# A change to a kernel

A Trainium2 kernel in raw Bass. Each change is traced through the code before it is run; then its result is given, and at the end why.

## The inputs

From the reference program:

~~~python
kernel_name = 'mk_hybrid_d1_jaxref_r8_1ef91c'
~~~

The reference program's inputs, by name, type and shape:

~~~text
L0_attn_a_x: float32 [4, 1024, 128]
L0_attn_a_Wq: float32 [128, 128]
L0_attn_a_Wk: float32 [128, 128]
L0_attn_a_Wv: float32 [128, 128]
L0_attn_a_lambda_params: float32 [4]
L0_attn_a_g1: float32 [128]
L0_attn_a_g2: float32 [8]
L0_attn_a_g3: float32 [128]
L0_attn_a_W1: float32 [128, 128]
L0_attn_a_W2: float32 [128, 128]
L0_attn_b_w_qkv: float32 [384, 128]
L0_attn_b_w_out: float32 [128, 128]
L0_attn_b_b_out: float32 [128]
L0_ffn_gate_w: float32 [32, 128]
L0_ffn_gate_up_w: float32 [32, 128, 128]
L0_ffn_down_w: float32 [32, 128, 64]
~~~

## The kernel

This version passes the check below. Parts that the changes do not touch are left out, as marked.

~~~python
from contextlib import ExitStack
import numpy as np
import concourse.bass as bass
from concourse import mybir
F32 = mybir.dt.float32
F32R = mybir.dt.float32r
BF16 = mybir.dt.bfloat16
I32 = mybir.dt.int32
ALU = mybir.AluOpType
ACT = mybir.ActivationFunctionType
AX_X = mybir.AxisListType.X
P = 128
ROWS, SEQ, D = 4, 1024, 128
T = 4
GT = T * P
G = SEQ // GT
TILES = SEQ // P
# ... lines 18 to 25 left out
QB = 32
WIN = 64
KW = WIN + QB
HG = P // QB
NB = P // QB
NEG = -3.0e38
TAKEN = -2.9e38
LN_EPS = 1e-5
RSQRT_MAGIC = float(0x5F3759DF)
RMS_EPS = float(np.finfo(np.float32).eps)
LAMBDA_INIT = 0.8 - 0.6 * float(np.exp(-0.3 * 0))
KV_SCALE = 1.0 / float(np.sqrt(D // 2))
Q_SCALE = 1.0 / float(np.sqrt(HD))
DEEP = 3
LAG = 3
WORK = 4
# ... lines 42 to 48 stand in the diff
IN_SIDE = ("x_turn", "qkv", "attnT", "mlp1", "mlp2", "moe_turn", "route", "weighT", "y_back",
           "seq_turn", "keys", "queries", "values", "proj")
TURN_OF = {"x_stats": "x_turn", "m_stats": "moe_turn", "s_stats": "seq_turn"}
def ahead(*steps):
    return [(name, n, 1) for name, n in steps]
def own(*steps):
    return [(name, n, 0) for name, n in steps]
def back(*steps):
    return [(name, n, -1) for name, n in steps]
PLAN = {
    "first": {
        0: back(("m_stats", 2), ("m_rstd", 2)) + own(("h_sq1", 1)),
        1: own(("h_red1", 1)),
        2: own(("h_newton1", 1)),
        3: back(("proj", 1)) + own(("h_newton2", 1), ("h_rg", 1)),
# ... lines 64 to 76 left out
    "second": {
        0: own(("mlp2", 1)) + ahead(("expo", 0)),
        1: own(("m_stats", 1), ("m_rstd", 1)) + ahead(("elu", 0), ("attend", 0)),
# ... lines 80 to 94 left out
    "third": {
# ... lines 96 to 98 left out
        3: ahead(("x_turn", 1), ("h_newton1", 0)) + back(("m_stats", 3), ("m_rstd", 3)),
# ... lines 100 to 112 left out
    "fourth": {
        0: ahead(("mlp2", 0), ("elu", 1), ("attend", 4)),
        1: ahead(("m_stats", 0), ("m_rstd", 0), ("qscale", 1)),
# ... lines 116 to 130 left out
    "attn": {
        8: back(("y_back", 3)),
        26: own(("proj", 0)),
# ... lines 134 to 136 left out
SPECIAL = {
    (0, "first"): {
# ... lines 139 to 142 left out
        4: own(("mlp2", 1), ("m_stats", 1), ("m_rstd", 1)) + ahead(("wterm", 0), ("attend", 1)),
# ... lines 144 to 155 left out
    (0, "third"): {
# ... lines 157 to 171 left out
        15: own(("values", 0)) + ahead(("m_stats", 0), ("m_rstd", 0)),
    },
    (0, "attn"): {
# ... lines 175 to 189 left out
        26: own(("proj", 0)),
    },
    (1, "first"): {
        0: back(("m_stats", 2), ("m_rstd", 2)) + own(("kvsum", 6)),
        1: own(("wterm", 6)),
        2: own(("wred", 6)),
        3: back(("proj", 1)) + own(("kvsum", 7)),
# ... lines 197 to 209 left out
    (1, "second"): {
# ... lines 211 to 214 left out
        4: own(("m_stats", 1), ("m_rstd", 1)),
# ... lines 216 to 226 left out
    (1, "third"): {
# ... lines 228 to 230 left out
        3: own(("keys", 0)) + ahead(("x_apply", 1), ("h_red1", 0)) + back(("m_stats", 3), ("m_rstd", 3)),
# ... lines 232 to 236 left out
        9: back(("route", 3), ("r_sum", 3)) + ahead(("h_gain", 0)),
        10: back(("top", 3)) + ahead(("qkv", 4), ("h_sum", 0), ("x_add", 0)),
        11: back(("weigh", 3)) + ahead(("qkv", 5)),
        12: back(("comb", 3)) + ahead(("attnT", 0)),
        13: back(("cnorm", 3)) + ahead(("qkv", 6)),
        14: back(("weighT", 3)) + ahead(("mlp1", 0)),
        15: ahead(("qkv", 7), ("expo", 1)),
    },
    (1, "fourth"): {
        **PLAN["fourth"],
        3: own(("queries", 0)) + ahead(("wterm", 4), ("attend", 5), ("wred", 4)),
# ... lines 248 to 255 stand in the diff
        22: own(("route", 2)),
        23: own(("r_sum", 2), ("top", 2), ("weigh", 2)),
        24: own(("comb", 2), ("cnorm", 2)),
        25: own(("weighT", 2)),
    },
    (ROWS, "second"): {
        2: back(("proj", 1), ("m_stats", 3), ("m_rstd", 3)),
        4: back(("m_apply", 3)),
        6: back(("moe_turn", 3), ("z_hi", 3)),
        7: back(("z_lo", 3)),
        8: back(("route", 3), ("r_sum", 3)),
# ... lines 267 to 276 left out
AHEAD = own(
# ... lines 278 to 285 left out
    ("kvsum", 5), ("wterm", 5), ("attend", 6), ("mlp2", 0), ("m_stats", 0), ("attend", 7), ("wred", 5),
    ("m_rstd", 0)) + ahead(("x_stats", 0), ("x_rstd", 0)) + own(
# ... lines 288 to 317 left out
def slots_of(place):
    return range(HOOKS * TILES + 3) if place == "attn" else range(CH)
def every_step():
    for name, n, row in AHEAD:
# ... lines 322 to 328 left out
SIDE_AT = {step: k for k, step in enumerate([step for step in ORDER if step[1] in IN_SIDE])}
NORMS = [step for step in ORDER if step[1] in TURN_OF]
NORM_AT = {(row, name[0], n): k for k, (row, name, n) in enumerate(NORMS)}
TURN_AT = [SIDE_AT[row, TURN_OF[name], n] for row, name, n in NORMS]
def hybrid_block(nc, x, wqkv_a, lam, g1, g2, g3, w1, w2, wqkv_b, wout, bout, wgate, wg, wu, wd, out):
    x_rows = x.rearrange("(r t p) d -> r p t d", r=ROWS, p=P)
    out_rows = out.rearrange("(r t p) d -> r p t d", r=ROWS, p=P)
    with ExitStack() as ctx:
        def sb(name, shape, dt=F32):
            return ctx.enter_context(nc.sbuf_tensor(name, shape, dt))
        def sem(name):
            return ctx.enter_context(nc.semaphore(name))
# ... lines 341 to 352 left out
        ident, same_query = sb("ident", [P, P]), sb("same_query", [P, HG, QB], BF16)
        ones_row, ones_col, minus_half = sb("ones_row", [1, P]), sb("ones_col", [P, 1]), sb("minus_half", [P, 1])
        head_bits, head_mask = sb("head_bits", [P, HG, HG]), sb("head_mask", [P, HG])
        q_mask = sb("q_mask", [P, HG])
        window = sb("window", [P, 2, NB, KW], BF16)
        x_buf, xs = sb("x_buf", [P, 2, TILES, D]), sb("xs", [P, TILES, D])
# ... lines 359 to 378 left out
        comb, combT = sb("comb", [P, T, NE]), sb("combT", [NE, 2, GT])
        comb_dram = nc.dram_tensor("comb_dram", (DEEP, NE, GT), F32, kind="Internal").ap()
        spread_w = sb("spread_w", [P, 2, EACH, GT])
        work = sb("work", [P, WORK, GT])
        yT = sb("yT", [P, GT])
        seqT, keysT = sb("seqT", [P, WIN + SEQ]), sb("keysT", [P, WIN + SEQ])
        qm = sb("qm", [P, G, NB * T, HG, QB])
        vals = sb("vals", [KW, 2, 2 * NB, D])
        v_tok = sb("v_tok", [P, T, D])
        v_dram = nc.dram_tensor("v_dram", (WIN + SEQ, D), F32, kind="Internal").ap()
        neg_max, prob_sum, prob_inv = (sb(n, [P, 2, NB * HG]) for n in ("neg_max", "prob_sum", "prob_inv"))
# ... lines 390 to 396 stand in the diff
        attn_a_loaded, small_loaded, down_loaded = sem("attn_a_loaded"), sem("small_loaded"), sem("down_loaded")
        gate_loaded, up_loaded = sem("gate_loaded"), sem("up_loaded")
        pool_const, ident_ready, masks_ready = sem("pool_const"), sem("ident_ready"), sem("masks_ready")
        lam_step, qkv_w_ready, bits_ready, head_mask_ready = (
            sem("lam_step"), sem("qkv_w_ready"), sem("bits_ready"), sem("head_mask_ready"))
        hi_ready, router_ready = sem("hi_ready"), sem("router_ready")
        gate_lo_ready, up_lo_ready = sem("gate_lo_ready"), sem("up_lo_ready")
        vector_step, pool_step = sem("vector_step"), sem("pool_step")
        side_ready, side_taken = sem("side_ready"), sem("side_taken")
        stats_ready, rstd_ready, z_ready = sem("stats_ready"), sem("rstd_ready"), sem("z_ready")
        qkv_ready, relu_ready, exp_ready, elu_ready, q_ready = (
            sem("qkv_ready"), sem("relu_ready"), sem("exp_ready"), sem("elu_ready"), sem("q_ready"))
        kv_terms_ready, kv_summed, w_terms_ready, attn_summed = (
            sem("kv_terms_ready"), sem("kv_summed"), sem("w_terms_ready"), sem("attn_summed"))
        squared, tok_summed, head_gain, head_scaled = (
            sem("squared"), sem("tok_summed"), sem("head_gain"), sem("head_scaled"))
        head_rms_ready, tok_rms_ready, gain_ready = sem("head_rms_ready"), sem("tok_rms_ready"), sem("gain_ready")
        attn_ready, attn_added, attn_a_done = sem("attn_ready"), sem("attn_added"), sem("attn_a_done")
        zhi_ready, logits_ready, top_ready, expd_ready = (
            sem("zhi_ready"), sem("logits_ready"), sem("top_ready"), sem("expd_ready"))
        comb_ready, comb_normed, combT_ready, combT_sent = (
            sem("comb_ready"), sem("comb_normed"), sem("combT_ready"), sem("combT_sent"))
        spread_loaded = sem("spread_loaded_even"), sem("spread_loaded_odd")
        gate_ready, up_ready = sem("gate_ready"), sem("up_ready")
        silu_ready, gated_ready, hid_gated = sem("silu_ready"), sem("gated_ready"), sem("hid_gated")
# ... lines 422 to 432 stand in the diff
        small_loads = [(qkv_b_w[:], wqkv_b), (out_w[:], wout), (bout_row[:], bout.rearrange("(a n) -> a n", a=1))]
        def wait(engine, semaphore, count):
            if count > 0:
                engine.wait_ge(semaphore, count)
        def chunk(row, f, s):
            return STAGE_AT[row, f] * CH + s
        def group(row, g):
            return row * G + g
        def tile(row, i):
            return row * TILES + i
        def x_of(row):
# ... lines 444 to 446 left out
        def attn_before(row, f):
            k = STAGE_AT[row, f]
            return STREAM_PERIOD[k] - 1 if k in STARTS and k else None
        def stream_end(row):
            return sum(period <= row for period in STREAM_PERIOD)
        def position(row, f, s):
            k = STAGE_AT[row, f]
            return (k - max(start for start in STARTS if start <= k)) * CH + s
        def rings_of(row, f):
            return RINGS[CH * STREAM_PERIOD.count(STREAM_PERIOD[STAGE_AT[row, f]])]
        def ring_of(row, f, s):
            return rings_of(row, f)[position(row, f, s)]
        def chunk_there(row, f, s):
            pos, rings = position(row, f, s), rings_of(row, f)
# ... lines 461 to 469 stand in the diff
                    steps[name](of_row, n)
        def run_ahead(steps, first=0):
            for name, n, row in AHEAD[first:]:
                if name in steps:
                    steps[name](row, n)
        block = ctx.enter_context(nc.Block())
        @block.sync
        def _(sp):
            def load_rows(row, g):
                if row >= 2:
                    sp.wait_ge(attn_b_done, group(row - 2, g) + 1)
# ... lines 481 to 483 left out
            for dst, src in attn_a_loads:
                sp.dma_start(dst, src).then_inc(attn_a_loaded, 16)
# ... lines 486 to 488 left out
            for dst, src in small_loads:
                sp.dma_start(dst, src).then_inc(small_loaded, 16)
            def send_weights(fg):
                sp.wait_ge(combT_ready, fg + 1)
                for loaded in spread_loaded:
                    wait(sp, loaded, 16 * QUARTERS * (fg - 2))
                sp.dma_start(comb_dram[fg % DEEP], combT[:, fg % 2]).then_inc(combT_sent, 16)
                sp.wait_ge(combT_sent, 16 * (fg + 1))
            def spread_quarter(fg, q):
                k = fg * QUARTERS + q
                wait(sp, hid_gated, (k - 1) * EACH)
# ... lines 500 to 502 left out
                for e in range(2):
                    sp.dma_start(spread_w[ED * e:ED * (e + 1), q % 2],
                                 of_pair[e, EACH * q:EACH * (q + 1)].unsqueeze(0).broadcast_to([ED, EACH, GT]))\
                      .then_inc(spread_loaded[q % 2], 16)
            def send_values(row, g):
                sp.wait_ge(values_ready, group(row, g) + 1)
                if g == 0:
                    for loaded in vals_loaded:
                        wait(sp, loaded, 16 * row * G)
# ... lines 512 to 514 left out
            def load_windows(row, pair):
                wait(sp, mix_ready, tile(row, 2 * pair) - 2)
                windows = bass.AP(v_dram.tensor, 2 * P * pair * D, [[D, KW], [QB * D, 2 * NB], [1, D]])
# ... lines 518 to 563 left out
        def _(pool):
            consts, steps_done = [0], [0]
            def const(ins):
                consts[0] += 1
                ins.then_inc(pool_const, 1)
                pool.wait_ge(pool_const, consts[0])
            def step(ins):
                steps_done[0] += 1
                ins.then_inc(pool_step, 1)
                pool.wait_ge(pool_step, steps_done[0])
# ... lines 574 to 587 left out
            def mask_identity():
                const(pool.memset(same_query[:], 0.0))
                for j in range(HG):
                    const(pool.affine_select(out=same_query[:], in_=same_query[:], compare_op=ALU.not_equal, fill=1.0,
                                             base=-QB * j, pattern=[[0, HG], [-1, QB]], channel_multiplier=1))
                const(pool.memset(head_bits[:], 1.0))
                const(pool.affine_select(out=head_bits[:], in_=head_bits[:], compare_op=ALU.is_ge, fill=0.0, base=0,
                                         pattern=[[-HG * HD, HG], [-HD, HG]], channel_multiplier=1))
                pool.affine_select(out=head_bits[:], in_=head_bits[:], compare_op=ALU.is_ge, fill=0.0,
                                   base=HD - 1, pattern=[[HG * HD, HG], [HD, HG]],
                                   channel_multiplier=-1).then_inc(bits_ready, 1)
                const(pool.memset(window[:], 0.0))
            def mask_rows(groups):
                for j in groups:
                    rows = window[QB * j:QB * (j + 1)]
                    const(pool.affine_select(out=rows, in_=rows, compare_op=ALU.is_gt, fill=NEG, base=0,
                                             pattern=[[0, 2], [0, NB], [1, KW]], channel_multiplier=-1))
                    const(pool.affine_select(out=rows, in_=rows, compare_op=ALU.is_ge, fill=NEG, base=WIN,
                                             pattern=[[0, 2], [0, NB], [-1, KW]], channel_multiplier=1))
            def mask_first():
                mask_rows((0,))
            def mask_rest():
                pool.wait_ge(kv_terms_ready, T)
                mask_rows(range(1, HG))
                for b in range(WIN // QB):
                    const(pool.memset(window[:, 0, b, 0:WIN - QB * b], NEG))
                const(pool.memset(vals[0:WIN, 0, 0], 0.0))
                pool.memset(keysT[:, 0:WIN], 0.0).then_inc(masks_ready, 1)
            def norm_rstd(row, kind, n):
# ... lines 617 to 620 left out
                if kind == "x":
                    step(pool.tensor_scalar(var_eps[:], var, 1.0 + RMS_EPS, RMS_EPS * LN_EPS, ALU.mult, ALU.add))
                else:
                    step(pool.tensor_scalar(var_eps[:], var, LN_EPS, None, ALU.add))
                step(pool.tensor_tensor(rstd[:, ring], var_eps[:], minus_half[:].broadcast_to(var_eps.shape), ALU.pow))
                step(pool.tensor_tensor(mean_rstd[:], mean, rstd[:, ring], ALU.mult))
                pool.tensor_scalar(shift[:, ring], mean_rstd[:], -1.0, None, ALU.mult).then_inc(rstd_ready, 1)
            def attend(row, i):
                pool.wait_ge(elu_ready, group(row, i // T) + 1)
                wait(pool, kv_summed, tile(row, i) - 1)
                k = elu[:, i % T, D:2 * D].rearrange("p (e h) -> p e h", e=HD)
                v = qkv[:, i % T, 2 * D:3 * D].rearrange("p (d h) -> p d h", d=HD)
                pool.tensor_tensor(
                    kv_terms[:, i % 2].rearrange("p (e d h) -> p e d h", e=HD, d=HD),
                    k.unsqueeze(2).broadcast_to([P, HD, HD, H]),
                    v.unsqueeze(1).broadcast_to([P, HD, HD, H]), ALU.mult).then_inc(kv_terms_ready, 1)
            def h_rg(row, g):
                pool.wait_ge(head_rms_ready, group(row, g) + 1)
                pool.tensor_tensor(gain[:].rearrange("p t (h d) -> p (t h) d", d=HD),
                                   head_rms[:].unsqueeze(2).broadcast_to([P, T * H, HD]),
                                   g2_row[:].unsqueeze(1).broadcast_to([P, T * H, HD]),
                                   ALU.mult).then_inc(head_gain, 1)
            def h_pow2(row, g):
                pool.wait_ge(tok_summed, group(row, g) + 1)
                step(pool.tensor_scalar(tok_ms[:], tok_ms[:], 1.0 / D, RMS_EPS, ALU.mult, ALU.add))
                pool.tensor_tensor(tok_rms[:], tok_ms[:], minus_half[:].broadcast_to(tok_rms.shape), ALU.pow).then_inc(tok_rms_ready, 1)
            def x_add(row, g):
                pool.wait_ge(attn_ready, group(row, g) + 1)
                x = x_of(row)[:, T * g:T * g + T]
                pool.tensor_tensor(x, x, attn_sum[:], ALU.add).then_inc(attn_added, 1)
            steps = {"w_lo": w_lo, "masks": masks, "attend": attend, "h_rg": h_rg, "h_pow2": h_pow2, "x_add": x_add,
                     "x_rstd": lambda row, n: norm_rstd(row, "x", n), "m_rstd": lambda row, n: norm_rstd(row, "m", n),
                     "s_rstd": lambda row, n: norm_rstd(row, "s", n)}
            run_ahead(steps)
            def hidden(row, f, s):
                n = chunk(row, f, s)
                if s % EACH == 0:
                    k = n // EACH
                    pool.wait_ge(spread_loaded[k % 2], 32 * (k // 2 + 1))
                pool.wait_ge(gated_ready, n + 1)
                pool.tensor_tensor(work[:, n % WORK], work[:, n % WORK],
                                   spread_w[:, n // EACH % 2, s % EACH], ALU.mult).then_inc(hid_gated, 1)
            def normalise(row, i, half):
                count = 2 * tile(row, i) + half + 1
                pool.wait_ge(inv_ready, count)
                part = slice(half * HALF_BLOCKS, (half + 1) * HALF_BLOCKS)
# ... lines 667 to 672 stand in the diff
                        hidden(row, f, s)
                        run_steps(steps, period, place, s)
                else:
                    for i in range(TILES):
                        normalise(row, i, 0)
# ... lines 678 to 684 stand in the diff
        def _(act):
            def lam_step_exp(row, n):
                act.wait_ge(lam_step, 1)
                act.activation(lam_exp[:], lam_prod[:], ACT.Exp).then_inc(lam_step, 1)
            def side_product(row, name, n):
                act.wait_ge(side_ready, SIDE_AT[row, name, n] + 1)
            def copy_side(dst, row, name, n):
                side_product(row, name, n)
                act.activation(dst, side, ACT.Copy).then_inc(side_taken, 1)
            def norm_apply(row, kind, n):
                k = NORM_AT[row, kind, n]
# ... lines 696 to 705 left out
            def qkv_step(row, i):
                side_product(row, "qkv", i)
                wait(act, attn_summed, tile(row, i) - T + 1)
                wait(act, kv_terms_ready, tile(row, i) - T + 1)
                act.activation(qkv[:, i % T], side[:, 0:3 * D], ACT.Copy)
# ... lines 711 to 714 left out
            def qscale(row, g):
                act.wait_ge(elu_ready, group(row, g) + 1)
                q = elu[:, :, 0:D].rearrange("p t (h e) -> p t h e", e=HD)
                act.activation(q[:, :, :, 0:HALF], q[:, :, :, 0:HALF], ACT.Copy, scale=KV_SCALE)
                act.activation(q[:, :, :, HALF:], q[:, :, :, HALF:], ACT.Copy,
# ... lines 720 to 737 left out
            def z_hi_step(row, f):
                side_product(row, "moe_turn", f)
                act.activation(z_hi[:, STAGE_AT[row, f] % DEEP], side, ACT.Copy).then_inc(zhi_ready, 1)
# ... lines 741 to 745 left out
            def cnorm(row, f):
                act.wait_ge(comb_ready, STAGE_AT[row, f] + 1)
                for t in range(T):
                    a = act.activation(comb[:, t], comb[:, t], ACT.Copy, scale=top_inv[:, t:t + 1])
                a.then_inc(comb_normed, 1)
            def weighT(row, f):
                fg = STAGE_AT[row, f]
                side_product(row, "weighT", f)
                wait(act, combT_sent, 16 * (fg - 1))
                act.activation(combT[:, fg % 2], side[0:NE, :], ACT.Copy).then_inc(combT_ready, 1)
# ... lines 756 to 761 left out
            def queries(row, g):
# ... lines 763 to 765 left out
                for j in range(HG):
                    a = act.activation(qm[:, g, :, j, :], side.rearrange("p (b q) -> p b q", q=QB),
                                       ACT.Copy, scale=q_mask[:, j:j + 1])
                a.then_inc(side_taken, 1)
            def values(row, g):
                side_product(row, "values", g)
                wait(act, values_sent, 16 * (group(row, g) + 1) if group(row, g) else 0)
                act.activation(v_tok[:].rearrange("p t d -> p (t d)"), side, ACT.Copy).then_inc(values_ready, 1)
                act.wait_ge(values_ready, group(row, g) + 1)
                act.sem_inc(side_taken, 1)
            def silu(row, f, s):
                n = chunk(row, f, s)
                act.wait_ge(gate_ready, n + 1)
                wait(act, down_done, n - WORK + 1)
                act.activation(work[:, n % WORK], bank[GATE_BANKS[ring_of(row, f, s)]], ACT.Silu).then_inc(silu_ready, 1)
# ... lines 781 to 785 left out
                     "lam": lam_step_exp, "lead": lambda row, n: silu(row, 0, n)}
            run_ahead(steps)
            def y_copy(fg):
                act.wait_ge(down_done, (fg + 1) * CH)
                act.activation(yT[:], bank[Y_BANK], ACT.Copy).then_inc(y_copied, 1)
            def exponentials(row, i, hg):
                act.wait_ge(max_ready, tile(row, i) * HG + hg + 1)
                wait(act, probsT_ready, (tile(row, i) - 1) * NB)
                wait(act, inv_ready, 2 * (tile(row, i) - 1))
                for b in range(NB):
                    m = hg * NB + b
# ... lines 797 to 807 stand in the diff
                        if s == LAG and not starts_stream(row, f):
                            y_copy(STAGE_AT[row, f] - 1)
                        if s >= (FIRST if period == 0 else 1) or not starts_stream(row, f):
                            silu(row, f, s)
                        run_steps(steps, period, place, s)
                else:
                    exponentials(row, 0, 0)
# ... lines 815 to 822 stand in the diff
                        run_steps(steps, period, place, HOOKS * i)
                        if i + 1 < TILES:
                            exponentials(row, i + 1, 0)
                        run_steps(steps, period, place, HOOKS * i + 1)
                        if i + 1 < TILES:
                            exponentials(row, i + 1, 1)
# ... lines 829 to 835 stand in the diff
        @block.vector
        def _(dve):
            steps_done = [0]
            def step(ins):
                steps_done[0] += 1
                ins.then_inc(vector_step, 1)
                dve.wait_ge(vector_step, steps_done[0])
            def norm_stats(row, kind, n):
                k = NORM_AT[row, kind, n]
                src = xs if kind == "m" and n >= G else x_of(row)
                if kind == "x":
# ... lines 847 to 851 left out
                else:
                    dve.wait_ge(attn_b_done, group(row, n - G) + 1)
                wait(dve, stats_ready, k)
                wait(dve, z_ready, k - NORM_RING + 1)
                for t in range(T):
                    ins = dve.bn_stats(stats[:, t], src[:, T * (n % G) + t])
                step(ins)
                for t in range(T):
                    ins = dve.bn_aggr(moments[:, k % NORM_RING, t], stats[:, t])
                ins.then_inc(stats_ready, 1)
            def lam_step_coef(row, n):
                dve.wait_ge(lam_step, 2)
                step(dve.tensor_tensor(lam_diff[:], lam_exp[:, 0:1], lam_exp[:, 1:2], ALU.subtract))
                step(dve.tensor_scalar(lam_coef[:], lam_diff[:], LAMBDA_INIT, -KV_SCALE, ALU.add, ALU.mult))
            def elu_step(row, g):
                dve.wait_ge(exp_ready, group(row, g) + 1)
                dve.scalar_tensor_tensor(out=elu[:], in0=elu[:], scalar=-1.0, in1=qkv[:, :, 0:2 * D], op0=ALU.add,
                                         op1=ALU.max).then_inc(elu_ready, 1)
            def kvsum(row, i):
                dve.wait_ge(kv_terms_ready, tile(row, i) + 1)
                wait(dve, w_terms_ready, tile(row, i))
                dve.tensor_reduce(kv[:].rearrange("p (d e) -> p e d", e=HD),
                                  kv_terms[:, i % 2].rearrange("p (e d h) -> p e d h", e=HD, d=HD), AX_X,
                                  ALU.add).then_inc(kv_summed, 1)
# ... lines 876 to 884 left out
            def wterm(row, i):
                dve.wait_ge(q_ready, group(row, i // T) + 1)
                dve.wait_ge(kv_summed, tile(row, i) + 1)
                wait(dve, attn_summed, tile(row, i))
                q = elu[:, i % T, 0:D].rearrange("p (h e) -> p h e", e=HD)
                kv_by_d = kv[:].rearrange("p (d e) -> p d e", e=HD)
                dve.tensor_tensor(w_terms[:].rearrange("p (h d e) -> p h d e", h=H, d=HD),
                                  q.unsqueeze(2).broadcast_to([P, H, HD, HD]),
                                  kv_by_d.unsqueeze(1).broadcast_to([P, H, HD, HD]), ALU.mult).then_inc(w_terms_ready, 1)
            def wred(row, i):
                dve.wait_ge(w_terms_ready, tile(row, i) + 1)
                dve.tensor_reduce(attn[:, i // T, i % T], w_terms[:].rearrange("p (c e) -> p c e", e=HD), AX_X,
                                  ALU.add).then_inc(attn_summed, 1)
            def h_red1(row, g):
                dve.wait_ge(squared, 2 * group(row, g) + 1)
                step(dve.tensor_reduce(head_ms[:], squares[:].rearrange("p t (h d) -> p (t h) d", d=HD), AX_X,
                                       ALU.add))
            def newton_round():
                step(dve.tensor_tensor(newton[:], head_rms[:], head_rms[:], ALU.mult))
                step(dve.scalar_tensor_tensor(out=newton[:], in0=newton[:], scalar=-0.5, in1=head_ms[:],
                                              op0=ALU.mult, op1=ALU.mult))
                return dve.scalar_tensor_tensor(out=head_rms[:], in0=newton[:], scalar=1.5, in1=head_rms[:],
                                                op0=ALU.add, op1=ALU.mult)
            def h_newton1(row, g):
                wait(dve, head_gain, group(row, g))
                step(dve.tensor_scalar(head_ms[:], head_ms[:], 1.0 / HD, RMS_EPS, ALU.mult, ALU.add))
                step(dve.tensor_single_scalar(newton[:].bitcast(I32), head_ms[:].bitcast(I32), 1, ALU.arith_shift_right))
                step(dve.tensor_scalar(head_rms[:].bitcast(I32), newton[:].bitcast(I32), -1.0, RSQRT_MAGIC, ALU.mult,
                                       ALU.add))
                step(newton_round())
            def h_newton2(row, g):
                step(newton_round())
                newton_round().then_inc(head_rms_ready, 1)
            def h_scale(row, g):
                dve.wait_ge(head_gain, group(row, g) + 1)
                dve.tensor_tensor(attn[:, g], attn[:, g], gain[:], ALU.mult).then_inc(head_scaled, 1)
            def h_red2(row, g):
                dve.wait_ge(squared, 2 * group(row, g) + 2)
                dve.tensor_reduce(tok_ms[:], squares[:], AX_X, ALU.add).then_inc(tok_summed, 1)
            def h_sum(row, g):
                dve.wait_ge(gain_ready, group(row, g) + 1)
                wait(dve, attn_a_done, group(row, g))
                dve.tensor_tensor(attn_sum[:], attn[:, g], gain[:], ALU.mult).then_inc(attn_ready, 1)
            def add_side(dst, src, g, row, name, n, done, count):
                dve.wait_ge(side_ready, SIDE_AT[row, name, n] + 1)
                flat = "p t d -> p (t d)"
                dve.tensor_tensor(dst[:, T * g:T * g + T].rearrange(flat), src[:, T * g:T * g + T].rearrange(flat),
                                  side, ALU.add).then_inc(done, 1)
# ... lines 933 to 941 left out
            def r_sum(row, f):
# ... lines 943 to 947 left out
                dve.tensor_tensor(logits[:], logits[:], parts[:, :, 1], ALU.add).then_inc(logits_ready, 1)
                dve.wait_ge(logits_ready, 2 * fg + 2)
                dve.sem_inc(side_taken, 1)
            def top_step(row, f):
                fg = STAGE_AT[row, f]
                dve.wait_ge(logits_ready, 2 * fg + 2)
                for t in range(T):
                    ins = dve.max(top[:, t], logits[:, t])
                step(ins)
                dve.tensor_scalar(neg_top[:], top[:, :, 0], -1.0, None, ALU.mult).then_inc(top_ready, 1)
                for t in range(T):
                    ins = dve.match_replace(replaced[:, t], top[:, t], logits[:, t], NEG)
                step(ins)
            def comb_step(row, f):
# ... lines 962 to 965 left out
                step(dve.scalar_tensor_tensor(out=comb[:], in0=replaced[:], scalar=TAKEN, in1=expd[:],
                                              op0=ALU.is_lt, op1=ALU.mult))
                step(dve.tensor_reduce(top_sum[:], comb[:], AX_X, ALU.add))
# ... lines 969 to 972 left out
            def proj(row, g):
                wait(dve, x_stored[g], 16 * row)
                add_side(xs, x_of(row), g, row, "proj", g, attn_b_done, group(row, g) + 1)
            def gated(row, f, s):
# ... lines 977 to 979 left out
                dve.tensor_tensor(work[:, n % WORK], work[:, n % WORK], bank[UP_BANKS[ring_of(row, f, s)]],
                                  ALU.mult).then_inc(gated_ready, 1)
            steps = {"x_stats": lambda row, n: norm_stats(row, "x", n), "m_stats": lambda row, n: norm_stats(row, "m", n),
                     "s_stats": lambda row, n: norm_stats(row, "s", n), "lam": lam_step_coef, "elu": elu_step, "w_hi": w_hi, "w_lo": w_lo, "kvsum": kvsum, "wterm": wterm, "wred": wred,
                     "h_red1": h_red1, "h_newton1": h_newton1, "h_newton2": h_newton2, "h_scale": h_scale, "h_red2": h_red2, "h_sum": h_sum, "mlp2": mlp2,
                     "z_lo": z_lo_step, "r_sum": r_sum, "top": top_step, "comb": comb_step, "y_back": y_back, "proj": proj, "lead": lambda row, n: gated(row, 0, n)}
            norm_stats(0, "x", 0)
            dve.wait_ge(attn_a_loaded, 16 * len(attn_a_loads))
            dve.tensor_scalar(qkv_a_w[:], qkv_a_w[:], g1_col[:, 0:1], None, ALU.mult).then_inc(qkv_w_ready, 1)
            dve.tensor_tensor(lam_prod[:], lam_row[:, 0:4:2], lam_row[:, 1:4:2], ALU.mult).then_inc(lam_step, 1)
            step(dve.tensor_copy(router_hl[:, 0], router_w[:]))
            dve.tensor_tensor(router_hl[:, 1], router_w[:], router_hl[:, 0], ALU.subtract).then_inc(router_ready, 1)
            step(dve.tensor_scalar(g2_row[:], g2_row[:], 1.0 - LAMBDA_INIT, None, ALU.mult))
            run_ahead(steps, 2)
            dve.wait_ge(bits_ready, 1)
            dve.tensor_reduce(head_mask[:], head_bits[:].rearrange("p g j -> p j g"), AX_X, ALU.add)\
               .then_inc(head_mask_ready, 1)
            dve.wait_ge(head_mask_ready, 1)
            dve.tensor_scalar(q_mask[:], head_mask[:], Q_SCALE, None, ALU.mult).then_inc(head_mask_ready, 1)
            def maxima(row, i, pair):
                for hg in pair:
                    dve.wait_ge(scores_ready, tile(row, i) * HG + hg + 1)
                    wait(dve, probs_ready, (tile(row, i) - 2) * HG + hg + 1)
                    dve.tensor_reduce(neg_max[:, i % 2, hg * NB:(hg + 1) * NB],
                                      bank[hg][:, 0:NB * KW].rearrange("p (b k) -> p b k", k=KW),
                                      AX_X, ALU.max, negate=True).then_inc(max_ready, 1)
            def invert(row, i, half):
                dve.wait_ge(probs_ready, tile(row, i) * HG + HG // 2 * (half + 1))
                wait(dve, probs_normed, 2 * (tile(row, i) - 2) + half + 1)
                part = slice(half * HALF_BLOCKS, (half + 1) * HALF_BLOCKS)
                dve.reciprocal(prob_inv[:, i % 2, part], prob_sum[:, i % 2, part]).then_inc(inv_ready, 1)
            def turned(row, i, blocks):
                wait(dve, mix_ready, tile(row, i))
# ... lines 1013 to 1031 stand in the diff
                        if s == CH - 1 and STAGE_AT[row, f] in ENDS:
                            maxima(ENDS[STAGE_AT[row, f]], 0, (0, 1))
                        if s >= (FIRST if period == 0 else 1) or not starts_stream(row, f):
                            gated(row, f, s)
                        run_steps(steps, period, place, s)
                else:
                    for i in range(TILES):
# ... lines 1039 to 1048 stand in the diff
                        invert(row, i, 1)
                        if i:
# ... lines 1051 to 1063 stand in the diff
            def side_free(row, name, n):
                wait(pe, side_taken, SIDE_AT[row, name, n])
            def turn(row, kind, n, name):
                pe.wait_ge(z_ready, NORM_AT[row, kind, n] + 1)
                side_free(row, name, n)
                for t in range(T):
                    mm = pe.transpose(side[:, P * t:P * (t + 1)], z[:, NORM_AT[row, kind, n] % NORM_RING, t], ident[:])
                mm.then_inc(side_ready, 1)
            def qkv_step(row, i):
                side_free(row, "qkv", i)
                t = i % T
                pe.matmul(side[:, 0:3 * D], zT[:, P * t:P * (t + 1)], qkv_a_w[:],
# ... lines 1076 to 1130 left out
            def proj(row, g):
                side_free(row, "proj", g)
                pe.wait_ge(mix_picked, tile(row, T * g + T))
                pe.matmul(side.rearrange("p (t d) -> p t d", d=D), ones_row[:],
                          bout_row[:].unsqueeze(1).broadcast_to([1, T, D]), start=True, stop=False,
                          skip_group_check=True)
                for t in range(T):
                    mm = pe.matmul(side[:, P * t:P * (t + 1)], mixT[:, T * g + t], out_w[:], start=False,
                                   stop=(t == T - 1), skip_group_check=True)
                mm.then_inc(side_ready, 1)
            def gate_up(row, f, s):
                n, ring_of_chunk = chunk(row, f, s), ring_of(row, f, s)
                there, after = chunk_there(row, f, s), attn_before(row, f)
# ... lines 1144 to 1149 left out
                for w_hi, w_lo, banks, freed, ready in ((gate_hi, gate_lo, GATE_BANKS, silu_ready, gate_ready),
# ... lines 1151 to 1153 left out
                    elif after is not None and banks[ring_of_chunk] < HG:
                        pe.wait_ge(probs_ready, tile(after, TILES - 1) * HG + banks[ring_of_chunk] + 1)
                    elif after is not None:
                        for b in (NB - 2, NB - 1):
                            pe.wait_ge(*copied_of(after, TILES - 1, b))
                    dst = bank[banks[ring_of_chunk]]
                    pe.matmul(dst, w_hi[:, cols], h, start=True, stop=False)
                    pe.matmul(dst, w_hi[:, cols], l, start=False, stop=False)
                    pe.matmul(dst, w_lo[:, cols], h, start=False, stop=True).then_inc(ready, 1)
            steps = {"x_turn": lambda row, n: turn(row, "x", n, "x_turn"),
# ... lines 1164 to 1166 left out
                     "queries": queries, "values": values, "proj": proj,
                     "early": lambda row, n: gate_up(row, 0, n)}
            pe.wait_ge(ident_ready, 1)
            pe.wait_ge(attn_a_loaded, 16 * len(attn_a_loads))
            pe.wait_ge(qkv_w_ready, 1)
            pe.wait_ge(router_ready, 1)
            run_ahead(steps)
            pe.wait_ge(down_loaded, 16)
            def down(n):
                (row, f), c = STREAM[n // CH], n % CH
                pe.wait_ge(hid_gated, n + 1)
# ... lines 1178 to 1184 stand in the diff
                if i % T == 0:
                    pe.wait_ge(side_taken, SIDE_AT[row, "queries", i // T] + 1)
                if i == 0:
                    free = stream_end(row) * CH - 2 + pair[0] // 2
                    pe.wait_ge(silu_ready, free)
                    pe.wait_ge(gated_ready, free)
                for hg in pair:
                    if i:
                        pe.wait_ge(probs_ready, (tile(row, i) - 1) * HG + hg + 1)
                    feats = slice(QB * hg, QB * (hg + 1))
                    pe.matmul(bank[hg][:, 0:NB * KW], same_query[feats].rearrange("p j q -> p (j q)"),
                              window[feats, min(i, 1)].rearrange("p b k -> p (b k)"), start=True, stop=False,
                              tile_position=(QB * hg, 0), skip_group_check=True)
                for b in range(NB):
                    first = P * i + QB * b
                    for hg in pair:
                        feats = slice(QB * hg, QB * (hg + 1))
                        mm = pe.matmul(bank[hg][:, KW * b:KW * (b + 1)],
                                       qm[feats, i // T, NB * (i % T) + b].rearrange("p j q -> p (j q)"),
                                       keysT[feats, first:first + KW], start=False, stop=(b == NB - 1),
                                       tile_position=(QB * hg, 0), skip_group_check=True)
                        if b == NB - 1:
                            mm.then_inc(scores_ready, 1)
            def turn_probs(row, i, blocks):
                pe.wait_ge(probs_normed, 2 * (tile(row, i) + 1))
                for b in blocks:
                    if b >= 2:
                        pe.wait_ge(*copied_of(row, i, b - 2))
                    elif tile(row, i):
                        pe.wait_ge(*copied_of(0, tile(row, i) - 1, b + 2))
                    for hg in range(HG):
                        mm = pe.transpose(bank[4 + b % 2][0:KW, P * hg:P * (hg + 1)],
                                          probs[:, i % 2, hg * NB + b], ident[:])
                    mm.then_inc(probsT_ready, 1)
            def mix(row, i):
                pe.wait_ge(vals_loaded[i // 2 % 2], 16 * (tile(row, i) // 4 + 1))
# ... lines 1221 to 1227 stand in the diff
                        feats = slice(QB * hg, QB * (hg + 1))
                        mm = pe.matmul(bank[6][feats, P * b:P * (b + 1)],
                                       vals[:, i // 2 % 2, NB * (i % 2) + b, QB * hg:QB * (hg + 1)],
                                       probsT[:, b, P * hg:P * (hg + 1)], start=True, stop=True,
                                       tile_position=(0, QB * hg))
                mm.then_inc(mix_ready, 1)
            for period, place, row, f in SCHEDULE:
                if place != "attn":
                    for s in range(CH):
                        begun = starts_stream(row, f) and s < (EARLY if period else FIRST)
                        if s == CH - 1 and STAGE_AT[row, f] in ENDS:
# ... lines 1239 to 1244 left out
                else:
                    end, following = stream_end(row) * CH, STREAM[stream_end(row)]
                    for i in range(TILES):
# ... lines 1248 to 1250 left out
                        if i > 1:
                            mix(row, i - 2)
# ... lines 1253 to 1255 left out
                        if i + 1 < TILES:
# ... lines 1257 to 1265 left out
                    mix(row, TILES - 2)
                    gate_up(*following, 1)
                    run_steps(steps, period, place, HOOKS * TILES)
                    turn_probs(row, TILES - 1, (0, 1))
                    run_steps(steps, period, place, HOOKS * TILES + 1)
                    turn_probs(row, TILES - 1, (2, 3))
                    run_steps(steps, period, place, HOOKS * TILES + 2)
                    mix(row, TILES - 1)
# ... lines 1274 to 1304 left out
~~~

## The check

Each version is built for the chip and then run in the instruction-level simulator with its race detector on. The run must end, and the outputs must be finite and agree with the reference within bounds. A version can fail by a data race, a semaphore race, a deadlock, NaN or inf, wrong values, a read of memory that it has not written, or a refusal by the build. The simulator fills memory that was never written with NaN and refuses most reads of bytes that still belong to an earlier tile.

## Change 1, to the kernel above

~~~diff
--- before.py
+++ after.py
@@ -42,7 +42,6 @@
 EARLY = 2
 NORM_RING = 2
 HOOKS = 3
-ACT_BLOCK = 1
 HALF_BLOCKS = NB * HG // 2
 GATE_BANKS, UP_BANKS = (0, 2, 4), (1, 3, 5)
 Y_BANK, SIDE_BANK = 6, 7
@@ -248,8 +247,7 @@
     },
     (ROWS - 1, "attn"): {
         8: back(("y_back", 3)),
-        16: own(("proj", 0)),
-        17: own(("m_stats", 2), ("m_rstd", 2)),
+        17: own(("proj", 0), ("m_stats", 2), ("m_rstd", 2)),
         18: own(("m_apply", 2)),
         20: own(("moe_turn", 2), ("z_hi", 2)),
         21: own(("z_lo", 2)),
@@ -390,7 +388,7 @@
         probs = sb("probs", [P, 2, NB * HG, KW])
         probsT = sb("probsT", [KW, NB, HG * P])
         mixT = sb("mixT", [P, TILES, P])
-        mix_part = sb("mix_part", [P, 3, P])
+        mix_all = sb("mix_all", [P, NB * P])
         bank = [ctx.enter_context(nc.psum_tensor(f"bank{i}", [P, 512], F32))[:] for i in range(8)]
         side = bank[SIDE_BANK]
         x_loaded, x_stored = [[sem(f"x_loaded_{r}_{g}") for g in range(G)] for r in range(2)], (sem("x_stored_0"), sem("x_stored_1"))
@@ -422,11 +420,12 @@
         down_done, y_copied, moe_done = sem("down_done"), sem("y_copied"), sem("moe_done")
         scores_ready, max_ready, probs_ready = sem("scores_ready"), sem("max_ready"), sem("probs_ready")
         inv_ready, probs_normed = sem("inv_ready"), sem("probs_normed")
-        probsT_ready, probsT_copied, probsT_copied_act = (
-            sem("probsT_ready"), sem("probsT_copied"), sem("probsT_copied_act"))
+        probsT_ready, probsT_copied = sem("probsT_ready"), sem("probsT_copied")
         values_ready, values_sent = sem("values_ready"), sem("values_sent")
         vals_loaded = sem("vals_loaded_even"), sem("vals_loaded_odd")
-        mix_ready, mix_picked, attn_b_done = sem("mix_ready"), sem("mix_picked"), sem("attn_b_done")
+        mix_ready, mix_taken, mix_picked, attn_b_done = (
+            sem("mix_ready"), sem("mix_taken"), sem("mix_picked"), sem("attn_b_done"))
+        head_added = sem("head_added")
         attn_a_loads = [(qkv_a_w[:], wqkv_a), (g1_col[:], g1.rearrange("(p a) -> p a", a=1)),
                         (lam_row[:], lam.partition_broadcast(P)), (g2_row[:], g2.partition_broadcast(P)),
                         (g3_row[:], g3.partition_broadcast(P)), (w1_w[:], w1), (w2_w[:], w2), (router_w[:], wgate)]
@@ -461,9 +460,7 @@
             past = [back for back in range(1, pos + 1) if rings[pos - back] == rings[pos]]
             return chunk(row, f, s) - past[0] if past else None
         def copied_of(row, i, b):
-            if b == ACT_BLOCK:
-                return probsT_copied_act, tile(row, i) + 1
-            return probsT_copied, tile(row, i) * (NB - 1) + (b if b > ACT_BLOCK else b + 1)
+            return probsT_copied, tile(row, i) * NB + b + 1
         def run_steps(steps, period, place, at):
             for of_row, name, n in slot_steps(period, place, at):
                 if name in steps:
@@ -667,6 +664,13 @@
                 pr = probs[:, i % 2, part]
                 pool.tensor_tensor(pr, pr, prob_inv[:, i % 2, part].unsqueeze(2).broadcast_to([P, HALF_BLOCKS, KW]),
                                    ALU.mult).then_inc(probs_normed, 1)
+            def pick(row, i):
+                pool.wait_ge(mix_taken, tile(row, i) + 1)
+                heads = mix_all[:].rearrange("p (b j q) -> p b j q", b=NB, j=HG)
+                pool.tensor_tensor(heads[:, :, 0:2], heads[:, :, 0:2], heads[:, :, 2:4], ALU.add).then_inc(head_added, 1)
+                pool.wait_ge(head_added, tile(row, i) + 1)
+                pool.tensor_tensor(mixT[:, i].rearrange("p (b q) -> p b q", q=QB), heads[:, :, 0], heads[:, :, 1],
+                                   ALU.add).then_inc(mix_picked, 1)
             for period, place, row, f in SCHEDULE:
                 if place != "attn":
                     for s in range(CH):
@@ -678,7 +682,11 @@
                         run_steps(steps, period, place, HOOKS * i)
                         run_steps(steps, period, place, HOOKS * i + 1)
                         normalise(row, i, 1)
+                        if i > 1:
+                            pick(row, i - 2)
                         run_steps(steps, period, place, HOOKS * i + 2)
+                    pick(row, TILES - 2)
+                    pick(row, TILES - 1)
                     for last in range(3):
                         run_steps(steps, period, place, HOOKS * TILES + last)
         @block.scalar
@@ -797,11 +805,6 @@
                     a = act.activation(probs[:, i % 2, m], bank[hg][:, b * KW:(b + 1) * KW], ACT.Exp,
                                        bias=neg_max[:, i % 2, m:m + 1], accum_out=prob_sum[:, i % 2, m:m + 1])
                 a.then_inc(probs_ready, 1)
-            def turned_block(row, i):
-                wait(act, mix_ready, tile(row, i))
-                act.wait_ge(probsT_ready, tile(row, i) * NB + ACT_BLOCK + 1)
-                act.activation(probsT[:, ACT_BLOCK], bank[4 + ACT_BLOCK % 2][0:KW, :], ACT.Copy)\
-                   .then_inc(probsT_copied_act, 1)
             for period, place, row, f in SCHEDULE:
                 if place != "attn":
                     for s in range(CH):
@@ -815,8 +818,6 @@
                     exponentials(row, 0, 1)
                     for i in range(TILES):
                         exponentials(row, i, 2)
-                        if i:
-                            turned_block(row, i - 1)
                         exponentials(row, i, 3)
                         if i == 0:
                             y_copy(stream_end(row) - 1)
@@ -829,7 +830,6 @@
                         run_steps(steps, period, place, HOOKS * i + 2)
                     run_steps(steps, period, place, HOOKS * TILES)
                     silu(*STREAM[stream_end(row)], 0)
-                    turned_block(row, TILES - 1)
                     run_steps(steps, period, place, HOOKS * TILES + 1)
                     run_steps(steps, period, place, HOOKS * TILES + 2)
             y_copy(len(STREAM) - 1)
@@ -1013,19 +1013,12 @@
                 for b in blocks:
                     dve.wait_ge(probsT_ready, tile(row, i) * NB + b + 1)
                     dve.tensor_copy(probsT[:, b], bank[4 + b % 2][0:KW, :]).then_inc(probsT_copied, 1)
-            def pick(row, i):
+            def take_mix(row, i):
                 dve.wait_ge(mix_ready, tile(row, i) + 1)
-                mix = bank[6].rearrange("p (b j q) -> p j b q", b=NB, j=HG)
-                part = lambda a: a.rearrange("p (b q) -> p b q", q=QB)
-                step(dve.tensor_scalar(part(mix_part[:, 0]), mix[:, 0], head_mask[:, 0:1], None, ALU.mult))
-                for j in range(1, HG):
-                    dst = part(mix_part[:, j]) if j < HG - 1 else part(mixT[:, i])
-                    ins = dve.scalar_tensor_tensor(out=dst, in0=mix[:, j], scalar=head_mask[:, j:j + 1],
-                                                   in1=part(mix_part[:, j - 1]), op0=ALU.mult, op1=ALU.add)
-                    if j < HG - 1:
-                        step(ins)
-                    else:
-                        ins.then_inc(mix_picked, 1)
+                wait(dve, mix_picked, tile(row, i))
+                as_heads = lambda a: a.rearrange("p (b j q) -> p b j q", b=NB, j=HG)
+                of_head = head_mask[:].unsqueeze(1).unsqueeze(3).broadcast_to([P, NB, HG, QB])
+                dve.tensor_tensor(as_heads(mix_all[:]), as_heads(bank[6]), of_head, ALU.mult).then_inc(mix_taken, 1)
             for period, place, row, f in SCHEDULE:
                 if place != "attn":
                     for s in range(CH):
@@ -1039,10 +1032,10 @@
                         maxima(row, i, (2, 3))
                         invert(row, i, 0)
                         if i:
-                            turned(row, i - 1, (0,))
+                            turned(row, i - 1, (0, 1))
                         run_steps(steps, period, place, HOOKS * i)
                         if i > 1:
-                            pick(row, i - 2)
+                            take_mix(row, i - 2)
                         if i + 1 < TILES:
                             maxima(row, i + 1, (0, 1))
                         run_steps(steps, period, place, HOOKS * i + 1)
@@ -1051,13 +1044,13 @@
                             turned(row, i - 1, (2, 3))
                         run_steps(steps, period, place, HOOKS * i + 2)
                     run_steps(steps, period, place, HOOKS * TILES)
-                    pick(row, TILES - 2)
+                    take_mix(row, TILES - 2)
                     gated(*STREAM[stream_end(row)], 0)
-                    turned(row, TILES - 1, (0,))
+                    turned(row, TILES - 1, (0, 1))
                     run_steps(steps, period, place, HOOKS * TILES + 1)
                     turned(row, TILES - 1, (2, 3))
                     run_steps(steps, period, place, HOOKS * TILES + 2)
-                    pick(row, TILES - 1)
+                    take_mix(row, TILES - 1)
             y_back(ROWS - 1, MOE - 1)
         @block.tensor
         def _(pe):
@@ -1178,7 +1171,7 @@
                 if c == 0:
                     wait(pe, y_copied, n // CH)
                     if attn_before(row, f) is not None:
-                        pe.wait_ge(mix_picked, tile(attn_before(row, f), TILES))
+                        pe.wait_ge(mix_taken, tile(attn_before(row, f), TILES))
                 pe.matmul(bank[Y_BANK], down_w[:, c], work[:, n % WORK], start=(c == 0),
                           stop=(c == CH - 1)).then_inc(down_done, 1)
             def score(row, i, pair):
@@ -1221,7 +1214,7 @@
                 if i == 0:
                     pe.wait_ge(y_copied, stream_end(row))
                 else:
-                    pe.wait_ge(mix_picked, tile(row, i))
+                    pe.wait_ge(mix_taken, tile(row, i))
                 for b in range(NB):
                     pe.wait_ge(*copied_of(row, i, b))
                     for hg in range(HG):
~~~

### Trace

1. Hunks in order.
- `ACT_BLOCK` is removed.
- Last row's attention plan: `proj 0` moves from hook 16 to hook 17.
- `mix_part` becomes `mix_all` [P, 512] fp32.
- `probsT_copied_act` is removed; `mix_taken` and `head_added` are added.
- `copied_of` becomes `tile*NB + b + 1` on `probsT_copied`.
- Pool gains `pick`: reads and writes `mix_all`, writes `mixT`, increments `mix_picked`; called for i-2 after `normalise(row, i, 1)`, then for tiles 6 and 7.
- ACT loses `turned_block` and both calls.
- DVE `pick` becomes `take_mix`: bank 6 times `head_mask` into `mix_all`.
- DVE `turned` takes blocks (0, 1) in place of (0,).
- PE `down` and `mix` wait on `mix_taken` in place of `mix_picked`.

2. Counts of `probsT_copied`. With NB = 4, DVE copies blocks 0, 1, 2, 3 of each tile in order, so tile t block b gives 4t+b+1: 1..4 for tile 0, 125..128 for tile 31. `copied_of` matches. `copied_of(0, tile(row, i) - 1, b + 2)` for tile 8, b = 0 gives 31, block 2 of tile 7. All increments come from DVE, a strict FIFO, so the count is unambiguous.

3. Removed `turned_block`: it held waits on `mix_ready` and `probsT_ready`. `turned` carries both. Did ACT rely on them elsewhere? `exponentials` keeps its own `wait(act, probsT_ready, (tile-1)*NB)` for `probs` reuse. `values` overwrites `v_tok` behind `values_sent`. PSUM bank 5: DVE reads block 1 after count 4t+2; PE writes block 3 there only after `copied_of(row, i, 1)`. Bank 4 and bank 5 now have one reader engine.

4. Bank 6. `take_mix(i)` waits `mix_ready >= tile+1`. `mix(row, i)` waits `mix_taken >= tile(row, i)`, the read of the previous tile. For i = 0 it waits `y_copied`; that stream's `down` at c = 0 waited `mix_taken >= tile(attn_before, 8)`, all eight reads. The bank is free in each case.

5. `mix_all`. DVE write for tile t waits `mix_picked >= t`, the second Pool add of tile t-1. Pool waits `mix_taken >= t+1`, and `head_added >= t+1` between its adds; one increment per tile, 32 in all. All 512 columns are written before any read. Operands: DVE has one PSUM input, Pool only SBUF. The first add is in place on `heads[:, :, 0:2]` with a disjoint second input. Arithmetic: partition p keeps column group j where `head_mask[p, j]` is 1, and (j0+j2)+(j1+j3) is the earlier sum. `head_mask` is written on DVE ahead of the DVE wait on `head_mask_ready`.

6. `mixT` overwrite across rows. Pool writes `mixT[:, i]` of row r+1; PE `proj(r, 1)` reads tiles 4..7, at slot 3 of the following "first" place, or slot 2 of (ROWS, "second"). Chain: `proj` matmuls precede `mix(r+1, i)` on PE, matmuls complete in program order (the Trainium skill, "TensorE: Matmul & The Clock Gate"), then `mix_ready`, `mix_taken`, Pool write. Ordered. `proj` still waits `mix_picked >= tile(row, T*g+T)`, now counted by Pool alone.

7. Deadlock within an attention place? Pool iteration i: `normalise(i,0)`, hooks 3i, 3i+1, `normalise(i,1)`, `pick(i-2)`, hook 3i+2. DVE iteration i: `maxima(i,(2,3))`, `invert(i,0)`, `turned(i-1,(0,1))`, hook 3i, `take_mix(i-2)`, `maxima(i+1,(0,1))`, hook 3i+1, `invert(i,1)`, `turned(i-1,(2,3))`, hook 3i+2. `take_mix(i-2)` needs Pool `pick(i-3)` of iteration i-1, which needs DVE `invert(i-1,1)` and `take_mix(i-3)`, both earlier. `turned(i-1,(0,1))` needs PE blocks 0 and 1 of tile i-1; ACT formerly waited for block 1 before `exponentials(i,3)`, and DVE now waits after `invert(i,0)`. The PE loop lines that place `turn_probs` are left out. Block 1 follows block 0 inside one call in the printed tail, and needs only the copy of block 3 of tile i-2, made in DVE iteration i-1.

8. Hook 17 of row 3, i = 5. PE `proj(3,0)` waits `mix_picked >= 28`, Pool `pick(3,3)`, issued in iteration 5 after `normalise(5,1)` and before hook 17, so before Pool's `m_rstd`. It needs DVE `invert(5,1)` and `take_mix(3)`, both ahead of DVE hook 17. At hook 16 the DVE add would have blocked `invert(5,1)`; at 17 it does not. `invert(5,1)` needs scores (5; 2, 3) and `turned(4,(2,3))` needs PE blocks 2, 3 of tile 4. Whether PE issues these before its hook 17 is in the left-out lines; the printed tail puts `turn_probs (2, 3)` before the third hook. `m_stats 2` follows `proj` on DVE behind `attn_b_done`.

9. Pool tail. `pick(6)` and `pick(7)` come before hooks 24, 25, 26. `pick(7)` needs DVE `take_mix(7)`, which follows DVE hooks 24..26 and PE `mix(7)`, which follows PE hooks 24..26. Does anything in these need a Pool hook step? Rows 1 and 2 in PLAN, row 0 in SPECIAL: hook 26 is `proj 0`, needing `mix_picked` of tile 3, long done. Row 3: hooks 24, 25 hold `comb`, `cnorm`, `weighT`, none a Pool step. Lines 134 to 136 and 175 to 189 are left out.

10. Does the tail need the next stream's Pool work? DVE `gated(following, 0)` needs `silu`, whose wait is `down_done >= n - WORK + 1`, chunks of the earlier stream; PE `gate_up(following, 1)` needs earlier rings. `hidden` for chunk 0 comes after `pick(7)`, and `down` c = 0 already follows `mix(7)` on PE. `take_mix(6)` needs `pick(5)` of iteration 7, behind `normalise(7,1)` and DVE `invert(7,1)`, earlier on DVE. `take_mix(7)` needs `pick(6)`, unblocked by `take_mix(6)`. No cycle.

11. Semaphore ordering. `head_added`, `mix_taken` and `mix_picked` each have one incrementing engine. Successive Pool increments of `mix_picked` are separated by the `mix_taken` wait, whose DVE producer waited for the previous pick. Consecutive Pool instructions are no barrier between cores (the Trainium skill, "GPSIMD Engine Reference"), yet the only Pool read-after-write here has the `head_added` wait, and `normalise` touches `probs`, not `mix_all`.

12. Space. `mix_part` took 1536 bytes per partition, `mix_all` takes 2048: 512 more. The total cannot be formed from the printed lines. One net semaphore is added.

13. Weighing. No fault is shown by the printed lines. The riskiest new access is the DVE overwrite of `mix_all` against Pool's reads, closed by `wait(dve, mix_picked, tile(row, i))`. The residual risks are a cycle through the unprinted hook entries or PE order at hook 17, and SBUF room. The version is expected to pass.

Verdict before the run: it passes the check (chance of passing: 80 in 100).

### Result

The version passed the check. It also gave the right result on a Trainium2 chip.

## Why change 1 passed

A near version deadlocked:

~~~text
DeadlockException: Deadlock detected!
simulate(): machine quiescent with 38 timeline(s) still parked — deadlock:
  core 0 I-12623: parked on SemWait { wait: SyncWait { sync_type: semaphore, id: 179, ant_name: Some("mix_picked"), wait_mode: sem_ge_imm, wait_value: Some(28), wait_reg: None }, receive_overhead_ns: 29 }
  core 0 I-1634: parked on SemWait { wait: SyncWait { sync_type: semaphore, id: 169, ant_name: Some("inv_ready"), wait_mode: sem_ge_imm, wait_value: Some(60), wait_reg: None }, receive_overhead_ns: 35 }
[cut]
~~~

From that version to this one:

~~~diff
--- before.py
+++ after.py
@@ -248,6 +248,5 @@
     (ROWS - 1, "attn"): {
         8: back(("y_back", 3)),
-        16: own(("proj", 0)),
-        17: own(("m_stats", 2), ("m_rstd", 2)),
+        17: own(("proj", 0), ("m_stats", 2), ("m_rstd", 2)),
         18: own(("m_apply", 2)),
         20: own(("moe_turn", 2), ("z_hi", 2)),
~~~

The fragile place is the last row's `proj 0`. The rule comes from the code: a wait placed in an engine's stream must not depend on work issued later in that same stream.

PE `proj(3, 0)` waits `mix_picked >= tile(3, 4)` = 28. The change moves that increment to Pool `pick(3, 3)`, issued in iteration i = 5 after `normalise(row, i, 1)`. That call waits `inv_ready >= 2*29 + 1 + 1` = 60, which DVE `invert(3, 5, 1)` gives.

Hook 16 is `HOOKS * 5 + 1`, which DVE runs before `invert(row, i, 1)`. With `proj` there, DVE's `add_side` parks on `side_ready` from PE `proj`, PE waits for Pool, Pool waits for DVE. The message matches: I-12623 on `mix_picked` 28, PE `proj` (the other wait for 28, DVE `take_mix(3, 4)`, lies behind `invert(3, 5, 1)`, which has not run), and I-1634 on `inv_ready` 60, Pool's `normalise`. Such a cycle would hang a chip too (not run).

In the original kernel hook 16 was safe because DVE itself incremented `mix_picked` in `pick(row, i - 2)`, ahead of that hook.

The line `17: own(("proj", 0), ("m_stats", 2), ("m_rstd", 2))` puts the DVE add after `invert(3, 5, 1)`. On Pool, hook 17 follows `pick(3, 3)`, so `m_rstd` does not hold the pick back.

The trace in hindsight. Step 8 decided it: it computed the wait of 28, traced it to `pick(3,3)` behind `normalise(5,1)`, and stated that hook 16 would block `invert(5,1)`. The near version's deadlock is that cycle. One sentence of step 3 is false as written: bank 4 is also in `GATE_BANKS`, so ACT `silu` still reads it; in bank 4 only the copies of the turned blocks now have one reader engine. Step 10 left out the printed waits of `silu` on `gate_ready` and of `gate_up` on `probs_ready`; neither needs the next stream's Pool work. Step 13 ranked the `mix_all` overwrite as riskiest, while the runs point to the hook position. Steps 6, 7, 8 and 9 rested on left-out lines: the schedule, the PE loop order and the unprinted attention hooks; step 12 had no space total. The pass settles those doubts: no cycle through the unprinted entries, and `mix_all` fits.

To carry over. When the increment of a semaphore moves to another engine or to a later point in a loop, take each wait on it, compute its count, and check that the new producer does not depend on an instruction queued behind that wait's consumers. Scheduled slots such as hook numbers have to be rechecked against the new position.
